# A change to a kernel

A Trainium2 kernel in raw Bass. Each change is traced through the code before it is run; then its result is given, and at the end why.

## The inputs

From the reference program:

~~~python
kernel_name = 'mk_xattn_ffn_d2_seqx_r8_8b6f01'
~~~

The reference program's inputs, by name, type and shape:

~~~text
x: float32 [4, 256, 512]
ctx_1024: float32 [4, 64, 128]
_lenS2: int32 [4]
mask_SxS2_ff0: float32 [256, 64]
L0_ffn_gate_q: int32 [1792, 512]
L0_ffn_gate_s: float32 [1792, 4]
L0_ffn_up_q: int32 [1792, 512]
L0_ffn_up_s: float32 [1792, 4]
L0_ffn_down_q: int32 [512, 1792]
L0_ffn_down_s: float32 [512, 14]
L1_xattn_L_sy: float32 [64, 64]
L1_xattn_L_gy_w: float32 [64, 128]
L1_xattn_L_gy_b: float32 [64]
L1_xattn_L_yy_w: float32 [512, 64]
L1_xattn_L_yy_b: float32 [512]
L1_xattn_L_ys: float32 [256, 512]
L1_xattn_L_ss: float32 [256, 64]
L1_xattn_L_gs_w: float32 [256, 128]
L1_xattn_L_gs_b: float32 [256]
L1_xattn_Wa_s: float32 [64, 64]
L1_xattn_Wa_h: float32 [64, 128]
L1_xattn_ba: float32 [64]
L1_xattn_conv_w: float32 [10, 1, 101]
L1_xattn_Wa_f: float32 [64, 10]
L1_xattn_va: float32 [64]
L1_ffn_gate_w: float32 [16, 512]
L1_ffn_u: float32 [896, 512]
L1_ffn_g: float32 [896, 512]
L1_ffn_d: float32 [512, 896]
~~~

## The kernel

This version passes the check below. Parts that the changes do not touch are left out, as marked.

~~~python
from contextlib import ExitStack
import numpy as np
import concourse.bass as bass
from concourse import mybir
ALU = mybir.AluOpType
ACT = mybir.ActivationFunctionType
F32 = mybir.dt.float32
F16 = mybir.dt.float16
BF16 = mybir.dt.bfloat16
I32 = mybir.dt.int32
U32 = mybir.dt.uint32
AX = mybir.AxisListType
P = 128
B, S, H = 4, 256, 512
T, D = 64, 128
NCH = 2
CL = S // NCH
KT = H // P
# ... lines 19 to 68 left out
def build(nc, a, out):
    with ExitStack() as ctx:
# ... lines 71 to 76 left out
        xT = sb("xT", [P, KT, B * CL])
# ... lines 78 to 91 left out
        interT = sb("interT", [P, IT0, B * CL])
# ... lines 93 to 168 left out
        uT = reuse[0:J + 1, S * 12:S * 12 + B * CL].rearrange("p (b l) -> p b l", b=B)
# ... lines 170 to 181 left out
        wg, wu, wd = [[in_tiles(words[:, part, lo:hi], k) for part in (1, 0)]
                      for lo, hi, k in ((0, nw, KT), (nw, 2 * nw, KT), (2 * nw, 2 * nw + IT0 * H, IT0))]
        x_part = [in_tiles(xT[:].rearrange("p k t -> p (k t)").bitcast(F16)[:, i * KT * B * CL:(i + 1) * KT * B * CL], KT) for i in range(2)]
        i_part = [in_tiles(interT[:].rearrange("p k t -> p (k t)").bitcast(F16)[:, i * IT0 * B * CL:(i + 1) * IT0 * B * CL], IT0) for i in range(2)]
        m1 = KT * I1
        w1_places = ((0, m1, KT), (m1, 2 * m1, KT), (2 * m1, 3 * m1, IT1))
        w1g, w1u, w1d = [[in_tiles(words[:, part, lo:hi], k) for part in (1, 0)] for lo, hi, k in w1_places]
# ... lines 189 to 195 left out
        wT_both = [behind(B * CL, NE).bitcast(F16) for c in range(NCH)]
        wT = [[both[:, i * B * CL:(i + 1) * B * CL] for i in range(2)] for both in wT_both]
        x1_part = []
        for c in range(NCH):
            both = behind(KT * B * CL).bitcast(F16)
            x1_part.append([in_tiles(both[:, i * KT * B * CL:(i + 1) * KT * B * CL], KT) for i in range(2)])
# ... lines 202 to 211 left out
        def w1_piece(q):
            if q < 4 * KT:
                part, k, o0, o1 = q // (2 * KT), q // 2 % KT, q % 2 * (I1 // 2), (q % 2 + 1) * (I1 // 2)
            else:
                part, k, o0, o1 = 2, q - 4 * KT, 0, H
            parts = (w1g, w1u, w1d)[part]
            src = (a["g1T"], a["u1T"], a["d1T"])[part][k * P:(k + 1) * P, o0:o1]
            return src, tanh_sb[:, q % 2, 0:o1 - o0], parts[0][:, k, o0:o1], parts[1][:, k, o0:o1]
        PIECES = 4 * KT + IT1
        names = """vareps_ready mv_ready rstd_ready attn_in values_in rec_in setup_in w1_in fin_in out_done
            ln_ready tr_done xT_ready chain pchain achain
            kbd_ready score_done sub_done exp_done pt_done pt_copied av_part attn_done
            product_ready high_ready low_ready low_odd xl_ready act_ready ih_ready gu_done th_done inter_done down_done x_added
            rec_done rin_ready
            vbd_zero setup_v setup_mm setup_cp mask_ready scale_ready
            pre_done th_s th_full th_lo_ready eb_done et_done mx_ready eh_ready ex_ready el_ready sum_done ah_done hg_done rinv_ready ahn_ready
# ... lines 228 to 236 left out
        SETUP = 25
        DPART = [(0, 3), (3, 6), (6, 9), (9, 12), (12, 14)]
        LAST = 8 + len(DPART) - 1
        STEPS = 10
        def weight_slice(n):
            if n < 8:
                lo, size = n * I0, I0
            else:
                i0, i1 = DPART[n - 8]
                lo, size = 2 * nw + i0 * H, (i1 - i0) * H
            return (scales[n % 4][:, 0:size], wbig[:, lo:lo + size].bitcast(I32), words[:, 1, lo:lo + size], words[:, 0, lo:lo + size])
        def slices_at(k, g, lag):
            n = KT * (k - 1) + g - lag
            return [n] if 0 < k < B and n >= 0 else []
        def scores_of(k):
            return scores[k % 2 if k < B else 1]
        def ln_of(k):
            return k if k < B else B + k
        def attention_bank(k, kind, n):
            if k < B:
                return bank[2 * kind + n % 2]
            return bank[(k + (0, 1, 1 + KT)[kind] + (n % 4)) % 2]
# ... lines 259 to 269 stand in the diff
            tiles = [tile_steps(c * B + b) for b in range(B)]
            for b in range(B):
                for j in range(STEPS):
                    if c == 0 and b > 0 and j < STEPS // 2:
                        continue
                    next(tiles[b])
                    yield
                    if c == 0 and b + 1 < B and j >= STEPS // 2:
                        next(tiles[b + 1])
                        yield
        @block.sync
        def _(sp):
            sp.dma_start(x_sb[:, 0, :], a["x"][0, 0:CL, :]).then_inc(x_in[0], 16)
            sp.dma_start(ident[:], a["c_ident"]).then_inc(s["attn_in"], 16)
            sp.dma_start(headsel[:], a["c_headsel"]).then_inc(s["attn_in"], 16)
            sp.dma_start(krep[:], a["krep"]).then_inc(s["attn_in"], 16)
            sp.dma_start(mask_sb[:], a["mask_SxS2_ff0"].rearrange("(c p) t -> p c t", p=P)).then_inc(s["values_in"], 16)
            sp.dma_start(x_sb[:, 1:B, :], a["x"][1:B, 0:CL, :].rearrange("b p h -> p b h")).then_inc(x_in[1], 16)
            sp.wait_ge(s["vbd_zero"], 1)
            for b in range(B):
                v = a["ctx_1024"][b].rearrange("t (g d) -> t g d", g=8)
                for h in range(2):
# ... lines 292 to 298 left out
            sp.dma_start(x_sb[:, B:2 * B, :], a["x"][:, CL:2 * CL, :].rearrange("b p h -> p b h")).then_inc(x_in[2], 16)
# ... lines 300 to 334 left out
            for k in range(NCH * B):
                c, b = divmod(k, B)
                sp.wait_ge(s["x_added"], 3 * B + c * B + k + 1)
                sp.dma_start(out[b, c * CL:(c + 1) * CL, :], x_sb[:, k, :]).then_inc(s["out_done"], 16)
            sp.wait_ge(s["out_done"], 16 * NCH * B)
        @block.gpsimd
        def _(pool):
# ... lines 342 to 353 left out
            def low_part(n):
                product, _, high, low = weight_slice(n)
                pool.wait_ge(s["high_ready"], n + 1)
                nc.gpsimd.tensor_tensor(low, product, high, ALU.subtract).then_inc(s["low_ready"], 1)
# ... lines 358 to 389 left out
            def hidden_low(base, tiles, other=None):
                for it in range(tiles):
                    n = base + it
                    if other is not None:
                        for _ in range(6 if it == 0 else 3):
                            next(other, None)
                    pool.wait_ge(s["ih_ready"], n + 1)
                    nc.gpsimd.tensor_tensor(i_part[1][:, it, :], act_sb[:, n % 2, :], i_part[0][:, it, :], ALU.subtract).then_inc(s["inter_done"], 1)
# ... lines 398 to 404 left out
            nc.gpsimd.tensor_scalar(lssT[:, 0:J], lssT[:, 0:J], 0.5, None, ALU.mult)
            nc.gpsimd.tensor_scalar(lssT[:, 2 * J:4 * J], lssT[:, 2 * J:4 * J], 0.5, None, ALU.mult)
            nc.gpsimd.tensor_scalar(lsyT[:], lsyT[:], 0.5, None, ALU.mult)
            nc.gpsimd.tensor_scalar(wasT[:], wasT[:], 0.5, None, ALU.mult)
            nc.gpsimd.tensor_scalar(lgsT[:, J:2 * J], lgsT[:, J:2 * J], 2.0, None, ALU.mult).then_inc(s["scale_ready"], 1)
            nc.gpsimd.memset(xs[:], 0.0)
            nc.gpsimd.memset(s2[:], 0.0).then_inc(s["s_ready"], 1)
            nc.gpsimd.memset(sh[:], 0.0).then_inc(s["sh_ready"], 1)
            nc.gpsimd.memset(sl[:], 0.0).then_inc(s["sl_ready"], 1)
            nc.gpsimd.memset(vah[:], 0.0)
            nc.gpsimd.memset(vae[:], 0.0).then_inc(s["pchain"], 1)
            pool.wait_ge(s["pchain"], 3)
            nc.gpsimd.memset(uT[J:J + 1, :, :], 1.0).then_inc(s["pchain"], 1)
            pool.wait_ge(s["pchain"], 4)
            nc.gpsimd.tensor_copy(vah[0:J, 0, :], va2[0:J, 0:1].broadcast_to([J, TH]))
            nc.gpsimd.tensor_copy(vae[0:J, 0, :], va2[0:J, 0:1].broadcast_to([J, B])).then_inc(s["pchain"], 1)
            pool.wait_ge(s["pchain"], 5)
            nc.gpsimd.tensor_copy(vah[J:P, 1, :], va2[J:P, 0:1].broadcast_to([J, TH]))
            nc.gpsimd.tensor_copy(vae[J:P, 1, :], va2[J:P, 0:1].broadcast_to([J, B])).then_inc(s["setup_v"], 1)
            pool.wait_ge(s["setup_v"], 1)
            nc.gpsimd.tensor_copy(identb[:], ident[:]).then_inc(s["identb_ready"], 1)
            for j in range(4 * B, 5 * B):
# ... lines 427 to 450 stand in the diff
                nc.gpsimd.tensor_tensor(x1_part[c][1][:, :, cols], xT[:, :, cols], x1_part[c][0][:, :, cols], ALU.subtract).then_inc(s["xl_ready"], 1)
            now = [0]
            work = background(now)
            for l in range(S):
                now[0] = l
# ... lines 456 to 465 stand in the diff
                    rstd_of(6 * B + c * B + b)
                    yield
                for b in range(B):
                    input_low(c, b)
                    yield
                yield
                yield
            for _ in prelude(1):
                pass
            hidden_low(2 * IT0 + IT1, IT1)
        @block.vector
        def _(dve):
            chain = [0]
            def link(ins):
                chain[0] += 1
                ins.then_inc(s["chain"], 1)
                dve.wait_ge(s["chain"], chain[0])
            def moments(n, k):
                q = n % 2
                link(nc.vector.bn_stats(stats[:, q, :], x_sb[:, k, :]))
                nc.vector.bn_aggr(mv[:, q, :], stats[:, q, :]).then_inc(s["mv_ready"], 1)
            def normalise(n, k):
# ... lines 488 to 491 left out
                nc.vector.tensor_scalar(xn[:, q, :], x_sb[:, k, :], mv[:, q, 0:1], rstd[:, q, 0:1],
                                        ALU.subtract, ALU.mult).then_inc(s["ln_ready"], 1)
# ... lines 494 to 509 left out
            def low_part(n):
                product, _, high, low = weight_slice(n)
                dve.wait_ge(s["high_ready"], n + 1)
                nc.vector.tensor_tensor(low, product, high, ALU.subtract).then_inc(s["low_odd"], 1)
            def input_low(n, b):
                dve.wait_ge(s["xT_ready"], n + 1)
                nc.vector.tensor_tensor(x_part[1][:, :, b * CL:(b + 1) * CL], bank[n % 2][:].rearrange("p (k t) -> p k t", k=KT),
                                        x_part[0][:, :, b * CL:(b + 1) * CL], ALU.subtract).then_inc(s["xl_ready"], 1)
            def attention(k):
# ... lines 519 to 521 left out
                for kt in range(KT):
# ... lines 523 to 533 left out
                    nc.vector.tensor_tensor(v, v, sc_max.unsqueeze(2).broadcast_to([P, 8, T]), ALU.subtract).then_inc(s["sub_done"], 1)
# ... lines 535 to 537 left out
                for g in range(4):
# ... lines 539 to 544 left out
                    if k == B - 1 and g > 1:
                        input_low(B + g - 2, g - 2)
# ... lines 547 to 550 left out
                if k == B - 1:
                    input_low(B + 2, 2)
# ... lines 553 to 562 left out
            def swiglu(base, tiles, expert_weights, other=None):
                for it in range(tiles):
                    n = base + it
                    if other is not None:
                        for _ in range(3):
                            next(other, None)
# ... lines 569 to 594 left out
            input_low(2 * B - 1, B - 1)
            low_part(LAST - 1)
            swiglu(0, IT0, False, chunk_steps(1, attention))
            layernorms(3 * B, [B, B + 1, B + 2, B + 3], lambda i: input_low(3 * B + i - 1, i - 1) if 0 < i < 3 else None)
# ... lines 599 to 608 left out
            def in_halves(dst, src):
                link(nc.vector.tensor_copy(dst[:, 0], src))
                nc.vector.tensor_tensor(dst[:, 1], src, dst[:, 0], ALU.subtract).then_inc(s["part_ready"], 1)
            def in_parts(dst, src):
                for j in range(2):
                    link(nc.vector.tensor_copy(dst[:, j], src))
                    link(nc.vector.tensor_tensor(src, src, dst[:, j], ALU.subtract))
                nc.vector.tensor_copy(dst[:, 2], src).then_inc(s["part_ready"], 1)
            for b in range(B):
                add_residual(b, bank[6 + b % 2], s["down_done"], b + 1, 1 / WSCALE)
                if b < 2:
                    input_low(3 * B + 2 + b, 2 + b)
# ... lines 621 to 634 left out
            halves = [slice(256 * half, 256 * half + 256) for half in range(2)]
            now = [0]
            def due(step, late):
                while now[0] < 2 * step + late:
                    yield
            def gate_tile(it):
                n, t = IT0 + it, first_step(it)
                q = n % 2
                for half, cols in enumerate(halves):
                    yield from due(t + 4 + half, 1 - half)
                    dve.wait_ge(s["th_done"], n + 1)
                    dve.wait_ge(s["inter_done"], n - 1)
                    nc.vector.scalar_tensor_tensor(act_sb[:, q, cols], tanh_sb[:, q, cols], 1.0, bank[3 + q][:, cols],
                                                   ALU.add, ALU.mult).then_inc(s["gated"], 1)
                    yield
                for half, cols in enumerate(halves):
                    yield from due(t + 5 + half, 1 - half)
                    dve.wait_ge(s["gated"], 2 * it + half + 1)
                    last = nc.vector.scalar_tensor_tensor(act_sb[:, q, cols], act_sb[:, q, cols], 0.5 / WSCALE ** 2, bank[5 + q][:, cols],
                                                          ALU.mult, ALU.mult)
                    if half == 1:
# ... lines 656 to 658 left out
            def hidden_low(n, it, t):
                for half, cols in enumerate(halves):
                    yield from due(t + half, 1 - half)
                    dve.wait_ge(s["ih_ready"], n + 1)
                    last = nc.vector.tensor_tensor(i_part[1][:, it, cols], act_sb[:, n % 2, cols], i_part[0][:, it, cols], ALU.subtract)
                    if half == 1:
                        last.then_inc(s["inter_done"], 1)
                    yield
            def expert_tile(it):
# ... lines 668 to 670 left out
                for half, cols in enumerate(halves):
                    yield from due(t + 2 + half, 1 - half)
                    dve.wait_ge(s["th_done"], n + 1)
                    dve.wait_ge(s["inter_done"], n - 1)
                    nc.vector.scalar_tensor_tensor(act_sb[:, q, cols], tanh_sb[:, q, cols], 1.0, g[:, cols], ALU.add, ALU.mult).then_inc(s["gated"], 1)
                    yield
                for half, cols in enumerate(halves):
                    yield from due(t + 4, half)
                    dve.wait_ge(s["eu_done"], it + 1)
                    dve.wait_ge(s["gated"], 2 * (IT0 + it) + half + 1)
                    nc.vector.scalar_tensor_tensor(act_sb[:, q, cols], act_sb[:, q, cols], 0.5 / WSCALE ** 2, u[:, cols],
                                                   ALU.mult, ALU.mult).then_inc(s["upped"], 1)
                    yield
                for half, cols in enumerate(halves):
                    yield from due(t + 5, half)
                    dve.wait_ge(s["gu_done"], n + 1)
                    dve.wait_ge(s["upped"], 2 * it + half + 1)
                    last = nc.vector.tensor_tensor(act_sb[:, q, cols], act_sb[:, q, cols], w[:, cols], ALU.mult)
                    if half == 1:
                        last.then_inc(s["act_ready"], 1)
                    yield
                yield from hidden_low(n, it, t + 6)
            def residual(k, bk, ready, count, scale, t):
                for half, cols in enumerate(halves):
                    yield from due(t, half)
                    dve.wait_ge(ready, count)
                    last = nc.vector.scalar_tensor_tensor(x_sb[:, k, cols], bk[:, cols], scale, x_sb[:, k, cols], ALU.mult, ALU.add)
                    if half == 1:
                        added[0] += 1
                        last.then_inc(s["x_added"], 1)
                    yield
            def norm(n, k, t):
                q = n % 2
                yield from due(t, 1)
                dve.wait_ge(s["x_added"], added[0])
                nc.vector.bn_stats(stats[:, q, :], x_sb[:, k, :]).then_inc(s["stat_ready"], 1)
                stat[0] += 1
                yield
                yield from due(t + 1, 0)
                dve.wait_ge(s["stat_ready"], stat[0])
# ... lines 711 to 717 stand in the diff
                    if half == 1:
                        last.then_inc(s["ln_ready"], 1)
                    yield
            stat = [0]
            def routing(t):
                yield from due(t, 0)
                dve.wait_ge(s["lg_done"], 1)
                logits = bank[3][:, 0:B * NE].rearrange("p (b e) -> p b e", b=B)
                link(nc.vector.tensor_reduce(lmax, logits, AX.X, ALU.max))
                nc.vector.tensor_tensor(lg, logits, lmax.broadcast_to([P, B, NE]), ALU.subtract).then_inc(s["lgx_ready"], 1)
                yield
                yield from due(t + 1, 0)
                dve.wait_ge(s["pe_exp"], 1)
                for b in range(B):
                    ins = nc.vector.max(top8[:, b, :], probs[:, b, :])
                ins.then_inc(s["top_ready"], 1)
                yield
                dve.wait_ge(s["top_ready"], 1)
                for b in range(B):
                    ins = nc.vector.max_index(idx8[:, b, :], top8[:, b, :], probs[:, b, :])
                ins.then_inc(s["top_ready"], 1)
                yield
                nc.vector.tensor_tensor(tsum, top8[:, :, 0:1], top8[:, :, 1:2], ALU.add).then_inc(s["top_ready"], 1)
                dve.wait_ge(s["top_ready"], 3)
                nc.vector.reciprocal(trec, tsum)
                nc.vector.tensor_copy(idxf, idx8[:, :, 0:2]).then_inc(s["top_ready"], 1)
                yield
                dve.wait_ge(s["top_ready"], 4)
                nc.vector.tensor_tensor(top8[:, :, 0:2], top8[:, :, 0:2], trec.broadcast_to([P, B, 2]), ALU.mult)
                for j in range(2):
                    ins = nc.vector.tensor_tensor(wsel[:, j], iota[:].unsqueeze(1).broadcast_to([P, B, NE]),
                                                  idxf[:, :, j:j + 1].broadcast_to([P, B, NE]), ALU.is_equal)
                ins.then_inc(s["top_ready"], 1)
                yield
                dve.wait_ge(s["top_ready"], 5)
                for j in range(2):
                    ins = nc.vector.tensor_tensor(wsel[:, j], wsel[:, j], top8[:, :, j:j + 1].broadcast_to([P, B, NE]), ALU.mult)
                ins.then_inc(s["top_ready"], 1)
                yield
                dve.wait_ge(s["top_ready"], 6)
                nc.vector.tensor_tensor(wsel[:, 0], wsel[:, 0], wsel[:, 1], ALU.add).then_inc(s["wsel_ready"], 1)
                yield
            def background():
                for it in range(IT0):
                    yield from gate_tile(it)
                for b in range(B):
                    t = DOWN0 + 8 * b + 8
                    yield from residual(B + b, bank[3 + b], s["down_done"], B + b + 1, 1 / WSCALE, t)
                    yield from norm(5 * B + b, B + b, t + 1)
                for p in range(PIECES):
                    _, staged, high, low = w1_piece(p)
                    yield from due(SPLIT + p, 1)
                    dve.wait_ge(s["split_high"], p + 1)
# ... lines 771 to 781 stand in the diff
                for it in range(IT1):
                    yield from expert_tile(it)
                for b in range(B):
                    yield from residual(b, bank[3 + b], s["down_done"], 2 * B + b + 1, 1 / WSCALE, DOWN1 + 3 * b + 3)
            work = background()
            def fill(l, late):
                now[0] = 2 * l + late
                next(work, None)
            def by_half(ap):
                return ap.rearrange("p (o b) -> p o b", o=2)
            for l in range(S):
                par = l % 2
                dve.wait_ge(s["sp_done"], l + 1)
                nc.vector.tensor_tensor(rs[:], bank[2][:, 0:8], rin[:, l, :], ALU.add)
                dve.wait_ge(s["th_full"], l + 1)
                nc.vector.tensor_tensor(th_lo, th, th_hi, ALU.subtract).then_inc(s["th_lo_ready"], 1)
                dve.wait_ge(s["eb_done"], l + 1)
                nc.vector.tensor_reduce(nmx[:], bank[1][:, 0:T], AX.X, ALU.max, negate=True).then_inc(s["mx_ready"], 1)
                fill(l, 0)
                dve.wait_ge(s["ex_ready"], l + 1)
                nc.vector.tensor_tensor(el[:], ex[:, par, :], eh[:], ALU.subtract).then_inc(s["el_ready"], 1)
                dve.wait_ge(s["sum_done"], l + 1)
# ... lines 804 to 828 left out
                nc.vector.tensor_tensor(sl[:], s2[:, 1 - par, :], sh[:], ALU.subtract).then_inc(s["sl_ready"], 1)
                fill(l, 1)
            def prelude(c):
# ... lines 832 to 845 left out
                nc.vector.tensor_tensor(lg, logits, lmax.broadcast_to([P, B, NE]), ALU.subtract).then_inc(s["lgx_ready"], 1)
# ... lines 847 to 869 left out
                nc.vector.tensor_tensor(wT[c][1], bank[6][0:NE, :], wT[c][0], ALU.subtract).then_inc(s["wT_low_ready"], 1)
# ... lines 871 to 877 left out
        def _(act):
            def copy_xT(n, b):
                act.wait_ge(s["tr_done"], n + 1)
                nc.scalar.activation(x_part[0][:, :, b * CL:(b + 1) * CL], bank[n % 2][:].rearrange("p (k t) -> p k t", k=KT), ACT.Copy).then_inc(s["xT_ready"], 1)
# ... lines 882 to 885 left out
            def attention(k):
# ... lines 887 to 891 left out
                nc.scalar.activation(xT_tile[c],
                                     attention_bank(k, 0, n)[:].rearrange("p (k t) -> p k t", k=KT), ACT.Copy).then_inc(s["xT_ready"], 1)
# ... lines 894 to 914 left out
            def tanh_gate(base, tiles, other=None):
                for it in range(tiles):
                    n = base + it
                    if other is not None:
                        for _ in range(3):
                            next(other, None)
# ... lines 921 to 931 left out
            def gates_input(c, b):
# ... lines 933 to 937 left out
                nc.scalar.activation(xT_rec[k % 2], bank[n % 2][:].rearrange("p (k t) -> p k t", k=KT), ACT.Copy).then_inc(s["xT_ready"], 1)
                yield
                act.wait_ge(s["rec_done"], k + 1)
                for gp in range(2):
                    last = nc.scalar.activation(rin[:, c * CL:(c + 1) * CL, gp * B + b:gp * B + b + 1],
                                                bank[4 + b % 2][:, gp * CL:(gp + 1) * CL].unsqueeze(2), ACT.Identity,
                                                bias=gbias[:, gp:gp + 1], scale=gscale[:, gp:gp + 1])
# ... lines 945 to 961 left out
            for gp in range(2):
                last = nc.scalar.activation(gbias[:, gp:gp + 1], gbias[:, gp:gp + 1], ACT.Copy, scale=gscale[:, gp:gp + 1])
            last.then_inc(s["achain"], 1)
            act.wait_ge(s["achain"], 1)
            for b in range(B):
                for _ in gates_input(0, b):
                    pass
                if b in (1, 2):
                    setup(b)
            now = [0]
            def due(step, late):
                while now[0] < 2 * step + late:
                    yield
            def tanh_tile(n, bk, ready, count, t):
                yield from due(t, 0)
                act.wait_ge(ready, count)
                act.wait_ge(s["act_ready"], n - 1)
                nc.scalar.activation(tanh_sb[:, n % 2, :], bk[:], ACT.Tanh, scale=0.5 / WSCALE).then_inc(s["th_done"], 1)
                yield
            def high_tile(n, it, t):
                yield from due(t, 0)
                hidden_high(n, it)
                yield
            def background():
                for it in range(IT0):
                    n, t = IT0 + it, first_step(it)
# ... lines 988 to 994 stand in the diff
                    nc.scalar.activation(xT_rec[k % 2], bank[3 + b][:].rearrange("p (k t) -> p k t", k=KT), ACT.Copy).then_inc(s["xT_ready"], 1)
                    yield
                    for gp in range(2):
                        yield from due(t + 4, gp)
                        act.wait_ge(s["rec_done"], k + 1)
                        last = nc.scalar.activation(rin[:, CL:2 * CL, gp * B + b:gp * B + b + 1], bank[3 + b][:, gp * CL:(gp + 1) * CL].unsqueeze(2),
                                                    ACT.Identity, bias=gbias[:, gp:gp + 1], scale=gscale[:, gp:gp + 1])
                        if gp == 1:
                            last.then_inc(s["rin_ready"], 1)
                        yield
                for p in range(PIECES):
                    _, staged, high, _ = w1_piece(p)
                    yield from due(SPLIT + p, 0)
# ... lines 1008 to 1031 stand in the diff
                for it in range(IT1):
                    n, t = 2 * IT0 + it, expert_step(it)
                    yield from tanh_tile(n, expert_bank(it, 0), s["eg_done"], it + 1, t + 2)
                    yield from high_tile(n, it, t + 6)
            work = background()
            def fill(l, late):
                now[0] = 2 * l + late
                next(work, None)
            for l in range(S):
                par = l % 2
                act.wait_ge(s["pre_done"], l + 1)
                nc.scalar.activation(th_hi, bank[0][:, 0:P], ACT.Tanh).then_inc(s["th_s"], 1)
                nc.scalar.activation(th, bank[0][:, 0:P], ACT.Tanh).then_inc(s["th_full"], 1)
                act.wait_ge(s["et_done"], l + 1)
                act.wait_ge(s["mx_ready"], l + 1)
                nc.scalar.activation(eh[:], bank[0][:, P:P + 8], ACT.Exp, bias=nmx[:, 0:1]).then_inc(s["eh_ready"], 1)
                nc.scalar.activation(ex[:, par, :], bank[0][:, P:P + 8], ACT.Exp, bias=nmx[:, 0:1]).then_inc(s["ex_ready"], 1)
                if l == S - 1:
                    break
                fill(l, 0)
                act.wait_ge(s["g_ready"], l + 1)
                nc.scalar.activation(xs[:, par, 4:12], gat[J:P, :], ACT.Tanh, scale=0.5)
                nc.scalar.activation(tfi[:], gat[0:J, :], ACT.Tanh, scale=0.5).then_inc(s["tg_ready"], 1)
# ... lines 1055 to 1058 left out
            def prelude(c):
# ... lines 1060 to 1069 left out
                for b in range(B):
                    act.wait_ge(s["tr_done"], 6 * B + c * B + b + 1)
                    for dst in (xT, x1_part[c][0]):
                        last = nc.scalar.activation(dst[:, :, b * CL:(b + 1) * CL], bank[6 + (b + 1) % 2][:].rearrange("p (k t) -> p k t", k=KT), ACT.Copy)
                    last.then_inc(s["xT_ready"], 1)
# ... lines 1075 to 1085 left out
        def _(pe):
            mm = nc.tensor.matmul
            def transposes(n):
                pe.wait_ge(s["ln_ready"], n + 1)
                if n >= 2:
                    pe.wait_ge(s["xT_ready"], n - 1)
# ... lines 1092 to 1094 left out
            def attention(k):
# ... lines 1096 to 1098 left out
                if n_ln >= 2:
                    pe.wait_ge(s["xT_ready"], n_ln - 1)
# ... lines 1101 to 1104 left out
                pe.wait_ge(s["xT_ready"], n_ln + 1)
# ... lines 1106 to 1140 left out
            def gate_up(base, tiles, g, u, x, weights=None, other=None):
                for it in range(tiles):
# ... lines 1143 to 1148 left out
                    for w, bk in ((g, bank[2 + n % 2]), (u, bank[4 + n % 2])):
                        for kt in range(KT):
# ... lines 1151 to 1153 left out
                            if other is not None and (w is g and kt == 2 or w is u and kt in (0, 2)):
                                next(other, None)
                    last.then_inc(s["gu_done"], 1)
            def down(inter, tiles, w, added, after=None):
                for b in range(B):
                    if added > 0 or b >= 2:
                        pe.wait_ge(s["x_added"], added + b - 1)
                    for it in range(tiles):
                        if b == 0 and (it == 0 or it >= tiles - 3):
                            pe.wait_ge(s["inter_done"], inter - tiles + max(it + 1, tiles - 3))
                        for ii, wi in ((0, 0), (0, 1), (1, 0)):
                            last = mm(bank[6 + b % 2][:], i_part[ii][:, it, b * CL:(b + 1) * CL], w[wi][:, it, :],
# ... lines 1166 to 1169 left out
            def input_transposes(n, b):
                if b >= 2:
                    pe.wait_ge(s["xl_ready"], B * (n // B // 2) + b - 1)
                transposes(n)
            def gates_input(c, b):
# ... lines 1175 to 1177 left out
                pe.wait_ge(s["xT_ready"], 4 * B + k + 1)
# ... lines 1179 to 1182 left out
                for gp in range(2):
                    for kt in range(KT):
                        last = mm(bank[4 + b % 2][:, gp * CL:(gp + 1) * CL], lys[:, kt, gp * P:(gp + 1) * P],
# ... lines 1186 to 1209 left out
            pe.wait_ge(s["xl_ready"], B)
# ... lines 1211 to 1224 left out
            pe.wait_ge(s["xl_ready"], 2 * B)
# ... lines 1226 to 1237 left out
            now = [0]
            def due(step):
                while now[0] < step:
                    yield False
            def gate_up_tile(it):
                n, t = IT0 + it, first_step(it)
                unit = 0
                for w, bk in ((wg, bank[3 + n % 2]), (wu, bank[5 + n % 2])):
                    for kt in range(KT):
                        for wi, xi in ((0, 0), (1, 0), (0, 1)):
                            yield from due(t + unit // 6)
                            if unit == 0 and it >= 2:
                                pe.wait_ge(s["act_ready"], n - 1)
                            last = mm(bk[:], w[wi][:, kt, it * P:(it + 1) * P], x_part[xi][:, kt, :],
                                      start=(kt == 0 and wi + xi == 0), stop=(kt == KT - 1 and xi == 1))
                            unit += 1
                            if unit == 24:
                                last.then_inc(s["gu_done"], 1)
                            yield True
            def down_rows(b, tiles, w, inter, t, pace):
                unit = 0
                for it in range(tiles):
                    for ii, wi in ((0, 0), (0, 1), (1, 0)):
                        yield from due(t + unit // pace)
                        if unit == 0:
                            pe.wait_ge(s["inter_done"], inter)
                        last = mm(bank[3 + b][:], i_part[ii][:, it, b * CL:(b + 1) * CL], w[wi][:, it, :],
                                  start=(it == 0 and ii + wi == 0), stop=(it == tiles - 1 and ii == 1))
                        unit += 1
                        if unit == 3 * tiles:
                            last.then_inc(s["down_done"], 1)
                        yield True
            def down_all():
                for b in range(B):
# ... lines 1272 to 1278 stand in the diff
                    if kt == KT - 1:
                        last.then_inc(s["tr_done"], 1)
                    yield True
# ... lines 1282 to 1291 stand in the diff
                                      start=(kt == 0), stop=(kt == KT - 1))
                            if gp == 1 and kt == KT - 1:
                                last.then_inc(s["rec_done"], 1)
                            yield True
            def either(first, second):
                while True:
                    one = next(first, None)
                    two = None if one else next(second, None)
                    if one is None and two is None:
                        return
                    yield bool(one or two)
            def first_outputs():
# ... lines 1304 to 1310 stand in the diff
                        mm(bank[3][0:J, cols], hy[:, h, :], ahist[:, rows, 4 * h:4 * h + 4], start=(h == 0), stop=False)
                        yield True
                    last = mm(bank[3][0:J, cols], lsyT[:], shist[:, rows, :], start=False, stop=True)
                    if part == 3:
                        last.then_inc(s["y_done"], 1)
# ... lines 1316 to 1322 stand in the diff
                        last = mm(bank[3 + b][:, P * part:P * part + P], uT[:, b, :], lyy[:, P * part:P * part + P], start=True, stop=True)
                        if part == 3:
# ... lines 1325 to 1334 stand in the diff
                        if b == B - 1 and kt == KT - 1:
                            last.then_inc(s["lg_done"], 1)
# ... lines 1337 to 1343 stand in the diff
                    if b == B - 1:
                        last.then_inc(s["wt_done"], 1)
                    yield True
            def expert_tile(it):
                n, t = 2 * IT0 + it, expert_step(it)
                unit = 0
                for w, j in ((w1g, 0), (w1u, 1)):
                    for kt in range(KT):
                        for wi, xi in ((0, 0), (1, 0), (0, 1)):
                            yield from due(t + unit // 6)
                            if unit == 0 and it >= 2:
                                pe.wait_ge(s["act_ready"], n - 1)
                            if unit == 12 and it >= 1:
                                pe.wait_ge(s["gated"], 2 * (IT0 + it))
                            last = mm(expert_bank(it, j)[:], w[wi][:, kt, it * P:(it + 1) * P], x1_part[0][xi][:, kt, :],
                                      start=(kt == 0 and wi + xi == 0), stop=(kt == KT - 1 and xi == 1))
                            unit += 1
                            if unit == 12:
                                last.then_inc(s["eg_done"], 1)
                            if unit == 24:
                                last.then_inc(s["eu_done"], 1)
                            yield True
                for wi in range(2):
                    yield from due(t + 4)
# ... lines 1368 to 1373 left out
            def background():
# ... lines 1375 to 1378 left out
                yield from due(expert_step(0))
# ... lines 1380 to 1382 left out
                pe.wait_ge(s["xl_ready"], 3 * B)
                for it in range(IT1):
                    yield from expert_tile(it)
                for b in range(B):
                    yield from down_rows(b, IT1, w1d, 2 * IT0 + IT1, DOWN1 + 3 * b, 7)
            work = background()
            def keep_busy(n):
                mm(bank[7][:, 0:n], identb[:], hg2[:, 0].rearrange("p h g -> p (h g)")[:, 0:n], start=True, stop=True)
            def fill(units, rest=512):
                for _ in range(units):
                    if not next(work, False):
# ... lines 1394 to 1396 left out
            for l in range(S):
                now[0] = l
# ... lines 1399 to 1403 left out
                for gp in range(2):
                    for j, st in ((0, sh), (1, sh), (2, sh), (0, sl), (1, sl)):
                        last = mm(bank[2][:, 4 * gp:4 * gp + 4], lss3[:, j, gp * P:(gp + 1) * P], st[:],
                                  start=(gp == 0 and j == 0 and st is sh), stop=(j == 1 and st is sl), skip_group_check=True)
# ... lines 1408 to 1419 left out
                pe.wait_ge(s["th_lo_ready"], l + 1)
# ... lines 1421 to 1423 left out
                def gates(parts, e, final):
                    for gp in range(2):
                        for j in parts:
                            for h in range(2):
                                mm(bank[2][:, 8 + 4 * gp:12 + 4 * gp], hg2[:, j, h, gp * P:(gp + 1) * P], e[:, 4 * h:4 * h + 4],
# ... lines 1429 to 1453 left out
            def prelude(c):
                for h in range(2):
                    mm(bank[6][0:J, :], hy[:, h, :], ahist[:, c * CL:(c + 1) * CL, 4 * h:4 * h + 4], start=(h == 0), stop=False)
                mm(bank[6][0:J, :], lsyT[:], shist[:, c * CL:(c + 1) * CL, :], start=False, stop=True).then_inc(s["y_done"], 1)
# ... lines 1458 to 1465 left out
                for b in range(B):
# ... lines 1467 to 1470 left out
                    else:
                        pe.wait_ge(s["xT_ready"], n - 1)
# ... lines 1473 to 1476 left out
                pe.wait_ge(s["xT_ready"], 6 * B + (c + 1) * B)
                for b in range(B):
                    for kt in range(KT):
                        last = mm(bank[7][:, b * NE:(b + 1) * NE], xT[:, kt, b * CL:(b + 1) * CL], gwT[:, kt, :], start=(kt == 0), stop=(kt == KT - 1))
# ... lines 1481 to 1483 left out
                for b in range(B):
                    last = nc.tensor.transpose(bank[6][0:NE, b * CL:(b + 1) * CL], wsel[:, 0, b, :], ident[:])
# ... lines 1486 to 1490 left out
            pe.wait_ge(s["xl_ready"], 4 * B)
            gate_up(2 * IT0 + IT1, IT1, w1g, w1u, x1_part[1], wT[1])
# ... lines 1493 to 1524 left out
~~~

## The check

Each version is built for the chip and then run in the instruction-level simulator with its race detector on. The run must end, and the outputs must be finite and agree with the reference within bounds. A version can fail by a data race, a semaphore race, a deadlock, NaN or inf, wrong values, a read of memory that it has not written, or a refusal by the build. The simulator fills memory that was never written with NaN and refuses most reads of bytes that still belong to an earlier tile. The race detector takes semaphore waits and drains, with what follows from them, as order. Queue order serves between TensorE's matmuls and transposes, except in the row-tile case below; on another engine it does not order a compute instruction's write after an earlier compute instruction's read, whatever the distance. It also counts as data races, when nothing orders them, two engines on one PSUM bank and 32-partition quadrant, reads included; two matmuls from different row tiles of one tiling mode into one bank and quadrant; and two Pool instructions in which different Q7 cores both read or both write the same 16 partitions, the cores being counted from each operand's start partition. A wait on an engine's compute instruction covers its earlier compute instructions. Most reads of SBUF or PSUM bytes last written under another tensor's name are refused, padding included.

## Change 1, to the kernel above

~~~diff
--- before.py
+++ after.py
@@ -259,11 +259,11 @@
         def first_step(it):
             return 1 + 4 * it
         DOWN0 = 61
-        SPLIT = 104
+        SPLIT = 106
         PRELUDE = 131
         def expert_step(it):
-            return 162 + 5 * it
-        DOWN1 = 200
+            return 174 + 5 * it
+        DOWN1 = 212
         def expert_bank(it, j):
             return bank[3 + (3 * it + j) % 4]
         def chunk_steps(c, tile_steps):
@@ -427,24 +427,31 @@
                 rstd_of(j)
             def background(now):
                 for b in range(B):
-                    while now[0] < DOWN0 + 8 * b + 10:
+                    while now[0] < DOWN0 + 8 * b + 11:
                         yield
                     rstd_of(5 * B + b)
                     yield
-                for b in range(B + 1):
-                    while now[0] < PRELUDE + 4 * b + 7:
-                        yield
+                for b in range(B + 2):
                     if b < B:
+                        while now[0] < PRELUDE + 4 * b + 12:
+                            yield
                         rstd_of(6 * B + b)
                         yield
-                    if b > 0:
-                        while now[0] < PRELUDE + 4 * b + 8:
+                    if b > 1:
+                        for kt0 in (0, 2):
+                            while now[0] < PRELUDE + 4 * b + 9 + kt0 // 2:
+                                yield
+                            input_half(b - 2, kt0)
                             yield
-                        input_low(0, b - 1)
-                        yield
                 pool.wait_ge(s["w1_in"], 48)
                 nc.gpsimd.tensor_copy(expert_half, expert).then_inc(s["expert_ready"], 1)
                 yield
+            def input_half(b, kt0):
+                cols, kts = slice(b * CL, (b + 1) * CL), slice(kt0, kt0 + 2)
+                pool.wait_ge(s["xT_ready"], 6 * B + b + 1)
+                last = nc.gpsimd.tensor_tensor(x1_part[0][1][:, kts, cols], xT[:, kts, cols], x1_part[0][0][:, kts, cols], ALU.subtract)
+                if kt0 > 0:
+                    last.then_inc(s["xl_ready"], 1)
             def input_low(c, b):
                 cols = slice(b * CL, (b + 1) * CL)
                 pool.wait_ge(s["xT_ready"], 6 * B + c * B + b + 1)
@@ -456,10 +463,11 @@
                 par = l % 2
                 pool.wait_ge(s["s_ready"], l + 1)
                 nc.gpsimd.tensor_copy(shist[:, l, :], s2[:, par, :]).then_inc(s["kept"], 1)
+                pool.wait_ge(s["th_lo_ready"], l + 1)
+                next(work, None)
                 pool.wait_ge(s["rinv_ready"], l + 1)
                 nc.gpsimd.tensor_tensor(ahist[:, l, :].rearrange("p (o b) -> p o b", o=2), ex[:, par, :].rearrange("p (o b) -> p o b", o=2),
                                         rinv[:, par:par + 1, :].broadcast_to([P, 2, B]), ALU.mult).then_inc(s["hist_done"], 1)
-                next(work, None)
             def prelude(c):
                 yield
                 for b in range(B):
@@ -711,7 +719,7 @@
                 nc.vector.bn_aggr(mv[:, q, :], stats[:, q, :]).then_inc(s["mv_ready"], 1)
                 yield
                 for half, cols in enumerate(halves):
-                    yield from due(t + 2, half)
+                    yield from due(t + 3, half)
                     dve.wait_ge(s["tr_done"], n - 1)
                     dve.wait_ge(s["rstd_ready"], n + 1)
                     last = nc.vector.tensor_scalar(xn[:, q, cols], x_sb[:, k, cols], mv[:, q, 0:1], rstd[:, q, 0:1], ALU.subtract, ALU.mult)
@@ -771,11 +779,11 @@
                     nc.vector.scalar_tensor_tensor(low, staged, WSCALE, high, ALU.mult, ALU.subtract).then_inc(s["split_done"], 1)
                     yield
                 for b in range(B):
-                    t = PRELUDE + 4 * b + 5
+                    t = PRELUDE + 4 * b + 9
                     yield from residual(b, bank[3 + b], s["yy_done"], b + 1, 1.0, t)
                     yield from norm(6 * B + b, b, t + 1)
-                yield from routing(PRELUDE + 25)
-                yield from due(PRELUDE + 30, 1)
+                yield from routing(PRELUDE + 35)
+                yield from due(PRELUDE + 42, 1)
                 dve.wait_ge(s["wT_ready"], 1)
                 nc.vector.tensor_tensor(wT[0][1], bank[4][0:NE, :], wT[0][0], ALU.subtract).then_inc(s["wT_low_ready"], 1)
                 yield
@@ -988,7 +996,7 @@
                     yield from tanh_tile(n, bank[3 + n % 2], s["gu_done"], n + 1, t + 4)
                     yield from high_tile(n, it, t + 6)
                 for b in range(B):
-                    k, t = B + b, DOWN0 + 8 * b + 13
+                    k, t = B + b, DOWN0 + 8 * b + 15
                     yield from due(t, 1)
                     act.wait_ge(s["tr_done"], 4 * B + k + 1)
                     act.wait_ge(s["rec_done"], k - 1)
@@ -1008,24 +1016,24 @@
                     act.wait_ge(w1_staged[p % 2], 16 * (p // 2 + 1))
                     nc.scalar.activation(high, staged, ACT.Copy, scale=WSCALE).then_inc(s["split_high"], 1)
                     yield
-                yield from due(PRELUDE + 2, 0)
+                yield from due(PRELUDE + 5, 0)
                 act.wait_ge(s["y_done"], 1)
                 act.wait_ge(s["fin_in"], 48)
                 nc.scalar.activation(uT[0:J, :, :], bank[3][0:J, :].rearrange("p (l b) -> p b l", b=B), ACT.Tanh, bias=bgy[:, 0:1]).then_inc(s["u_ready"], 1)
                 yield
                 for b in range(B):
                     for late, dst in enumerate((xT, x1_part[0][0])):
-                        yield from due(PRELUDE + 4 * b + 10, late)
+                        yield from due(PRELUDE + 4 * b + 16, late)
                         act.wait_ge(s["tr_done"], 6 * B + b + 1)
                         last = nc.scalar.activation(dst[:, :, b * CL:(b + 1) * CL], bank[3 + b][:].rearrange("p (k t) -> p k t", k=KT), ACT.Copy)
                         if late == 1:
                             last.then_inc(s["xT_ready"], 1)
                         yield
-                yield from due(PRELUDE + 25, 1)
+                yield from due(PRELUDE + 35, 1)
                 act.wait_ge(s["lgx_ready"], 1)
                 nc.scalar.activation(probs, lg, ACT.Exp).then_inc(s["pe_exp"], 1)
                 yield
-                yield from due(PRELUDE + 30, 0)
+                yield from due(PRELUDE + 42, 0)
                 act.wait_ge(s["wt_done"], 1)
                 nc.scalar.activation(wT[0][0], bank[4][0:NE, :], ACT.Copy).then_inc(s["wT_ready"], 1)
                 yield
@@ -1272,7 +1280,7 @@
                     yield from down_rows(b, IT0, wd, 2 * IT0, DOWN0 + 8 * b, 6)
             def turn(n, b, t):
                 for kt in range(KT):
-                    yield from due(t)
+                    yield from due(t + kt // 3)
                     if kt == 0:
                         pe.wait_ge(s["ln_ready"], n + 1)
                     last = nc.tensor.transpose(bank[3 + b][:, kt * P:(kt + 1) * P], xn[:, n % 2, kt * P:(kt + 1) * P], ident[:])
@@ -1282,10 +1290,10 @@
             def next_gates():
                 for b in range(B):
                     k = B + b
-                    yield from turn(4 * B + k, b, DOWN0 + 8 * b + 12)
+                    yield from turn(4 * B + k, b, DOWN0 + 8 * b + 13)
                     for gp in range(2):
                         for kt in range(KT):
-                            yield from due(DOWN0 + 8 * b + 14)
+                            yield from due(DOWN0 + 8 * b + 16 + (gp * KT + kt) // 4)
                             if gp == 0 and kt == 0:
                                 pe.wait_ge(s["xT_ready"], 4 * B + k + 1)
                             last = mm(bank[3 + b][:, gp * CL:(gp + 1) * CL], lys[:, kt, gp * P:(gp + 1) * P], xT_rec[k % 2][:, kt, :],
@@ -1304,7 +1312,7 @@
                 for part in range(4):
                     cols, rows = slice(P * part, P * part + P), slice(32 * part, 32 * part + 32)
                     for h in range(2):
-                        yield from due(PRELUDE)
+                        yield from due(PRELUDE + part)
                         if part + h == 0:
                             pe.wait_ge(s["hist_done"], CL)
                             pe.wait_ge(s["kept"], CL)
@@ -1316,7 +1324,7 @@
                     yield True
                 for b in range(B):
                     for part in range(4):
-                        yield from due(PRELUDE + 3)
+                        yield from due(PRELUDE + 6 + (4 * b + part) // 3)
                         if b + part == 0:
                             pe.wait_ge(s["u_ready"], 1)
                             pe.wait_ge(s["w1_in"], 48)
@@ -1325,10 +1333,10 @@
                             last.then_inc(s["yy_done"], 1)
                         yield True
                 for b in range(B):
-                    yield from turn(6 * B + b, b, PRELUDE + 4 * b + 9)
+                    yield from turn(6 * B + b, b, PRELUDE + 4 * b + 14)
                 for b in range(B):
                     for kt in range(KT):
-                        yield from due(PRELUDE + 23)
+                        yield from due(PRELUDE + 30 + b)
                         if b + kt == 0:
                             pe.wait_ge(s["xT_ready"], 7 * B)
                         last = mm(bank[3][:, b * NE:(b + 1) * NE], xT[:, kt, b * CL:(b + 1) * CL], gwT[:, kt, :], start=(kt == 0), stop=(kt == KT - 1))
@@ -1337,7 +1345,7 @@
                         if kt % 2 == 1:
                             yield True
                 for b in range(B):
-                    yield from due(PRELUDE + 29)
+                    yield from due(PRELUDE + 41)
                     if b == 0:
                         pe.wait_ge(s["wsel_ready"], 1)
                     last = nc.tensor.transpose(bank[4][0:NE, b * CL:(b + 1) * CL], wsel[:, 0, b, :], ident[:])
~~~

### Trace

1. Hunks in order.
- Constants: `SPLIT` 104→106, `expert_step` 162→174, `DOWN1` 200→212.
- Pool `background`: `rstd_of` moves to steps 72+8b and 143+4b. `input_low(0, b)` becomes two `input_half` calls over `x1_part[0][1]`, with one `xl_ready` increment.
- Pool loop: a `th_lo_ready` wait is added, and `next(work, None)` moves before the `rinv_ready` wait.
- DVE: `xn` moves to t+3, the prelude residual to +9, routing to +35, the low part of `wT` to +42.
- ACT: `xT_rec` copy to DOWN0+8b+15, `uT` to +5, `xT` copies to +16, exp to +35, `wT` to +42.
- PE: transposes, recurrence matmuls, y parts (bank 3), yy (banks 3 to 6), logits (bank 3) and `wsel` transposes (bank 4) are respread over steps.

2. Sizes. `DPART` ends at 14, so IT0=14. The old constants (162+5·IT1, just below DOWN1=200) and half-pieces of at most 512 point to IT1=7, hence PIECES=23. The splits then run at steps 106 to 128, before PRELUDE=131. The old last split was at 126. The last `rin` writes fall at DOWN0+24+19=104, both halves, so ACT is free by 106. The sync-side DMA lines that fill `tanh_sb` are left out; the piece order and counts are unchanged.

3. Does the new Pool wait close a cycle? DVE increments `th_lo_ready` once per l, after `sp_done` and `th_full`. ACT emits `th_full` before its `if l == S - 1: break`, so l=255 also reaches 256. Nothing printed before `th_lo_ready` in step l needs Pool's `hist_done` for the same l. Only DVE is printed as incrementing it. The `ahist` instruction still follows `pool.wait_ge(s["rinv_ready"], l + 1)`, so its operands `ex` and `rinv` keep their order.

4. Pool work in step l now precedes `ahist` of step l; a producer that runs only behind a wait for Pool's own later instructions would hang the loop. For b=0 of the next-gates phase: DVE residual at 69, `bn_stats` at (70, late 1), `bn_aggr` at (71, 0), Pool `rstd_of` at 72, `xn` at (73, 0) and (73, 1). Each wait looks at an earlier step. For b=3 all shift by 24: aggregate 95, rstd 96, xn 97. The next residual is 8 steps on, so no lag builds.

5. Prelude on DVE: for b=0 the residual is at 140, stats (141,1), aggregate (142,0), xn at (144,0) and (144,1). The residual of b=1 is also due at 144, but a fill takes one item, so it runs at (145,0) and (145,1). Stats then run at (146,0), the aggregate at (146,1), xn at 148. The lag is constant: aggregate at the end of 142+4b, Pool rstd at 143+4b, xn at 144+4b. For b=3 these are 154, 155, 156. The lag does not reach Pool's step.

6. Pool `input_half`, one item per step: rstd at 143, 147, 151; half (0,0) at 152, half (0,2) at 153; rstd b=3 at 155; tile 1 at 156 and 157; tile 2 at 158 and 159; tile 3 at 160 and 161; expert copy at 162. ACT copies are at 147, 151, 155, 159 with `xT_ready` raised at late 1. Tile 3 reads at 160, one step after its producer. The wait `6 * B + b + 1` names 25 to 28, the right counts. It also orders the read of `xT`, since the copy to `xT` precedes the incrementing copy on ACT.

7. Does `xl_ready` still reach 12? The first half increments nothing, the second increments once, so four more above 8. PE's `pe.wait_ge(s["xl_ready"], 3 * B)` covers the earlier half through the same engine. Slices 0:2 and 2:4 cover KT=4. All operands start at partition 0, so Q7 cores match. They are SBUF operands, legal for Pool.

8. PE in the next-gates phase: transposes kt 0 to 2 at 74+8b, kt 3 at 75+8b, after xn at (73+8b, 1). ACT copies at (76+8b, 1). Matmuls run at 77 and 78, and `rin` waits at 80. Can `down_rows` starve them? It has 6 units due per step at 69 to 75 and 77 to 83, and `either` prefers its first argument. The old code had 4 transposes in 73 and 74 beside 6 units each; if all of them kept to their steps, that would put capacity at about 8 or more. The new recurrence needs 8 units in 77 to 79, or into 80. Nine per step suffices. The fill calls are in left-out lines, so this stays a residual risk and not a finding.

9. Bank reuse there: the transposes to bank 3+b follow the DVE residual through `ln_ready`. The matmuls overwrite after `xT_ready`, and `rin` reads after `rec_done`. A group spread over two steps stays closed to other engines until its last increment.

10. Bank 3 in the prelude: y parts at 131 to 134, each part's group in sequence. `keep_busy` touches bank 7 only, so no start flag cuts a partial sum. `uT` is at 136; yy runs at 137 to 142 and waits `u_ready`, which orders the overwrite of bank 3. yy for b=0 ends at 138, the residual is at 140. For b=3: 142 against 153. The turn for b=0 is at 145 and 146, after all yy; the copy is at 147.

11. `xn` parity: the write for n waits `tr_done` ≥ n-1, that is, transposes up to n-2 are complete. For b=2 at 152 that is the turn of 145 to 146. `rstd` and `mv` slots are freed through the `mv_ready` and `rstd_ready` chain.

12. Routing: logits at 161 to 164 after `xT_ready` 28 at 159. DVE at (166,0), ACT exp at (166,1), DVE top at (167,0), `wsel_ready` at (169,1). Transposes at 172, ACT `wT` at (173,0), DVE low at (173,1), experts from 174. Logits in bank 3 were read before `wsel_ready`, which PE waited for. The wait before expert use of bank 4 lies in left-out lines.

13. Tail: the last expert tile starts at 204, its hidden low parts at (210,1) and (211,0), down from 212 to 223, last residual at 224. S is 256, so every generator ends inside the loop. `expert_half` at 162 precedes 174.

14. Weighing: no overtaken producer, changed count or new unordered access appears. The riskiest new access is Pool's read of `xT` and `x1_part[0][0]` at 160, closed by `pool.wait_ge(s["xT_ready"], 6 * B + b + 1)`. The remaining doubt is PE fill capacity, which would show as a deadlock. The forecast is a pass.

Verdict before the run: it passes the check (chance of passing: 83 in 100).

### Result

The version passed the check. It also gave the right result on a Trainium2 chip.

## Why change 1 passed

A near version deadlocked:

~~~text
DeadlockException: Deadlock detected!
simulate(): machine quiescent with 46 timeline(s) still parked — deadlock:
  core 0 I-12153: parked on SemWait { wait: SyncWait { sync_type: semaphore, id: 149, ant_name: Some("s_et_done"), wait_mode: sem_ge_imm, wait_value: Some(106), wait_reg: None }, receive_overhead_ns: 4 }
  core 0 I-134: parked on SemWait { wait: SyncWait { sync_type: semaphore, id: 176, ant_name: Some("s_split_done"), wait_mode: sem_ge_imm, wait_value: Some(1), wait_reg: None }, receive_overhead_ns: 0 }
[cut]
~~~

From that version to this one:

~~~diff
--- before.py
+++ after.py
@@ -260,5 +260,5 @@
             return 1 + 4 * it
         DOWN0 = 61
-        SPLIT = 104
+        SPLIT = 106
         PRELUDE = 131
         def expert_step(it):
~~~

The tightest place is the hand-over of the expert weight pieces from the Activation queue to the Vector queue. Activation handles one background item per fill. Its last `rin` items wait for `DOWN0 + 8 * b + 15` plus 4, which is 61+24+15+4 = 104 for b=3, one per half-step. With `SPLIT = 106`, piece 0 is issued at (106, 0) on Activation, and Vector's `dve.wait_ge(s["split_high"], p + 1)` comes at (106, 1).

With `SPLIT = 104`, both slots of step 104 are taken by `rin`, so piece 0 slips to the fill of step 105. That fill stands behind Activation's `act.wait_ge(s["et_done"], l + 1)`, value 106. Vector meanwhile waits in its late fill of step 104 for `split_high` 1 and never issues the `th_lo_ready` of step 105, for which PE waits. The message fits: one instruction parked on `s_et_done` at 106, likely Activation's, and I-134 parked on `s_split_done` at 1, likely the DMA queue that refills the staging. Activation's late fill and PE's `et_done` increment are in left-out lines. The rule comes from the code: in-order queues with blocking waits must not wait for an item placed later behind the waiter's own next step.

The trace in hindsight. The forecast was right. Step 2 came nearest to the deciding point: it counted the last `rin` at 104 and said "ACT is free by 106", which recounts correctly. It did not set Activation's (106, 0) against Vector's `split_high` wait at (106, 1), and step 14 named a Pool read instead, so the real risk was only half closed. Step 8's fill capacity of "about 8 or more" was inferred from the old schedule with the fill calls left out; the result settles that no deadlock came from it. Step 2's IT1=7 was also inferred, as was step 12's cover for bank 4; the pass settles that the expert use raised no fault.

To carry over. When background work on several in-order queues is rescheduled by step numbers, count the items that a fill takes on each queue (one on Activation and on Vector here) and check that every producer's real slot, after any lag from the preceding items, comes before the consumer's blocking wait.
